# Group-normalised dynamic depthwise convolutions around one dense convolution on signs

A Trainium2 kernel in raw Bass, and a series of changes to it. Each change is traced through the code, then its result is given.

For each of eight samples the kernel runs three depthwise layers whose taps come from a small network on group statistics, with one dense layer between the first and second. PE accumulates depthwise and dense products in `acc`; ScalarE and `DVE` evict them; SP, Pool and ScalarE move halos, signs and dense results by DMA. The dense layer turns `y` into signs in the `stage` buffers, writes them to `signs`, reloads them per window, sends results through `d_stage` and `dense_out`, and adds twelve pieces from three `d_in` slots back into `y`. The buffers `halo`, `stage`, `sign_in`, `d_stage`, `d_in` and two of the three `ahead` slots share bytes of one `arena`. Explicit semaphores with counts per sample, pair, batch or slot order every engine and every reuse of those bytes.

## The inputs

The reference program's inputs, by name, type and shape:

~~~text
x: float32 [8, 32, 384, 384]
L0_conv_w1: float32 [32, 128]
L0_conv_b1: float32 [128]
L0_conv_w2: float32 [128, 288]
L0_conv_b2: float32 [288]
L1_conv_W: float32 [32, 32, 3, 3]
L2_conv_w1: float32 [32, 128]
L2_conv_b1: float32 [128]
L2_conv_w2: float32 [128, 288]
L2_conv_b2: float32 [288]
L3_conv_w1: float32 [32, 128]
L3_conv_b1: float32 [128]
L3_conv_w2: float32 [128, 288]
L3_conv_b2: float32 [288]
~~~

## The kernel

This version passes the check below. Parts that the changes do not touch are left out, as marked.

~~~python
from contextlib import ExitStack
import numpy as np
import concourse.bass as bass
from concourse import mybir
from concourse.alu_op_type import AluOpType as ALU
ACT = mybir.ActivationFunctionType
AX = mybir.AxisListType
F32 = mybir.dt.float32
F16 = mybir.dt.float16
BF16 = mybir.dt.bfloat16
F8 = mybir.dt.float8e4
U8 = mybir.dt.uint8
B, C, H, W = 8, 32, 384, 384
HID = 128
TAPS = 9
S = 16
R = 8
CH = 1
P = S * CH * R
HV = C // CH
G = H // R
WS = W // S
N = G * WS
THIRDS = 3
KN = N // THIRDS
LAYERS = 4
DENSE = 1
DEPTHWISE = [0, 2, 3]
ND = len(DEPTHWISE)
GN_EPS = 1e-5
PAIRS = C // 2
STEP_MEANS, STEP_VAR, STEP_TAPS = PAIRS - 4, PAIRS - 3, PAIRS - 2
AHEAD_FIRST = 4
AHEAD_ACT = [(AHEAD_FIRST + i, i % 2) for i in range(PAIRS)]
AHEAD_WITH = [2, 6, 9, 13]
AHEAD_DVE = [(AHEAD_FIRST + PAIRS + n, 2) for n in range(len(AHEAD_WITH))]
AHEAD_LATE = [(AHEAD_FIRST + PAIRS + len(AHEAD_WITH) + n, (0, 2, 1)[n % 3]) for n in range(8)]
AHEAD = AHEAD_ACT + AHEAD_DVE + AHEAD_LATE
AHEAD_SLOTS = 3
LATE_WITH = [0, 1, 2, 4, 5, 6, 8, 9]
ARRIVE_WITH = 10
DVE_AHEAD = C - len(AHEAD_ACT)
LOAD_WITH = [g + (3 if 2 * g < AHEAD_FIRST else 7) for g in range(PAIRS)]
BATCH_PAIRS = 2
BATCHES = PAIRS // BATCH_PAIRS
BATCH_CH = 2 * BATCH_PAIRS
HALO_SLOTS = 3
W_CHUNKS = 2
TOP, BOTTOM, LEFT, RIGHT, CORNERS, ONES_ROW = 0, 16, 32, 40, 48, 52
HALF = P // 2
SP_COPIES = 8
POOL_COPIES = 8
SUBS = 32
WINDOWS = 6
WROWS = G // WINDOWS
WN = WROWS * WS
PITCH = WS + 1
PLANE = (WROWS + 2) * PITCH
STAGED = (G + 2) * PITCH
GROUPS = 4
D_SLOTS = 3
D_HALVES = 2
D_CH = C // D_HALVES
A_HALO = 0
A_W = A_HALO + HALO_SLOTS * BATCH_PAIRS * N * 4
A_STAGE = A_W + W_CHUNKS * (BATCH_CH + BATCH_PAIRS) * P * 4
A_END = A_STAGE + 2 * (BATCH_CH * STAGED + 4)
SIGN_BYTES = SUBS * PLANE + 64
A_SIGN = 0
A_DSTAGE = A_SIGN + 2 * SIGN_BYTES
A_D = A_DSTAGE + SUBS * WN * 2
A_DENSE_END = A_D + D_SLOTS * D_CH * WN * 2
ARENA = max(A_END, A_DENSE_END)
STAGE_BYTES = BATCH_CH * STAGED + 4
C_ONES = 0
C_SEL = C_ONES + P
C_OUTSIDE = C_SEL + ND * P
C_INSIDE = C_OUTSIDE + 4
C_DENSE = C_INSIDE + 4
C_MASKS = C_DENSE + 16 * TAPS
C_KEPT = C_DENSE
M_TY, M_TX = 3 * R, 3 * 4
M_BAND = 2 * (M_TY + M_TX) + 1
MASKS = M_BAND + 2 * P
C_ALL = C_MASKS + MASKS
# ... lines 86 to 149 left out
def act_channels(s, li):
    if li == 0:
        return [c for c in range(C) if c % BATCH_CH < 2] if s == 0 else [c for c, _ in AHEAD_ACT]
    return []
def dve_channels(s, li):
    if li == 0:
        return [c for c in range(C) if c % BATCH_CH >= 2] if s == 0 else []
    return list(range(C))
def stat_count(channels, s, li):
    return sum(len(channels(t, m)) for t in range(s + 1) for m in range(ND) if (t, m) <= (s, li))
def evictor(d, g, k):
    return "dve" if d % ND == 0 and k != 1 else "act"
def conv_preact_kernel(nc, x, w1, b1, w2, b2, w_dense, consts, out):
    ctx = ExitStack()
    with ctx:
        def sb(name, shape, dt):
            return ctx.enter_context(nc.sbuf_tensor(name, shape, dt))
        def sem(name):
            return ctx.enter_context(nc.semaphore(name))
# ... lines 169 to 198 left out
        acc = ctx.enter_context(nc.psum_tensor("acc", [P, 8, 512], F32))
        signs = nc.dram_tensor("signs", [P, C, STAGED // 2], F16, kind="Internal").ap()
        dense_out = nc.dram_tensor("dense_out", [WINDOWS, P, C, WN], F16, kind="Internal").ap()
        def part(start, size, dt):
            return arena[:, start // 4:(start + size) // 4].bitcast(dt)
        halo = arena[:, A_HALO // 4:A_W // 4].rearrange("p (k q n) -> p k q n", k=HALO_SLOTS, q=BATCH_PAIRS)
        w_all = arena[:, A_W // 4:A_STAGE // 4]
        w_center = w_all[:, 0:W_CHUNKS * BATCH_CH * P].rearrange("p (k c m) -> p k c m", k=W_CHUNKS, c=BATCH_CH)
        w_halo = w_all[:, W_CHUNKS * BATCH_CH * P:].rearrange("p (k q m) -> p k q m", k=W_CHUNKS, q=BATCH_PAIRS)
        ahead = [part(A_STAGE + k * N * 4, N * 4, F32) for k in range(2)] + [dense_stats[:].rearrange("p c w s -> p (c w s)")]
        stage_bytes = part(A_STAGE, 2 * STAGE_BYTES, F8)
        stage = [stage_bytes[:, k * STAGE_BYTES:k * STAGE_BYTES + BATCH_CH * STAGED]
                 .rearrange("p (c g w) -> p c g w", c=BATCH_CH, w=PITCH) for k in range(2)]
        sign_in = [part(A_SIGN + k * SIGN_BYTES, SIGN_BYTES, F8) for k in range(2)]
        sign_pairs = [part(A_SIGN + k * SIGN_BYTES, SIGN_BYTES, F16) for k in range(2)]
        d_stage = part(A_DSTAGE, SUBS * WN * 2, F16).rearrange("p (u n) -> p u n", u=SUBS)
        d_in = part(A_D, D_SLOTS * D_CH * WN * 2, F16).rearrange("p (k c n) -> p k c n", k=D_SLOTS, c=D_CH)
        raw = dense_stats[:].rearrange("p c w s -> p (c w s)")[:, 0:C * TAPS]
        raw_masks = arena[:, A_STAGE // 4:A_STAGE // 4 + MASKS]
        dense_taps = arena[:, A_END // 4:A_END // 4 + 16 * TAPS]
        ones = cst[:, C_ONES:C_ONES + P]
        ps_gmean = acc[:, 6, 0:C]
        ps_half = acc[:, 6, C:2 * C]
        ps_var = acc[:, 6, 2 * C:3 * C]
        ps_sign = acc[:, 6, 3 * C:3 * C + PAIRS * THIRDS].rearrange("p (g k) -> p g k", k=THIRDS)
        ps_taps = acc[:, 7, 0:C * TAPS]
# ... lines 225 to 264 left out
        neg_seen = sem("neg_seen")
        sign_ready = sem("sign_ready")
        sign_out = [sem(f"sign_out{k}") for k in range(2)]
        sign_loaded = [sem(f"sign_loaded{k}") for k in range(2)]
        dense_full = sem("dense_full")
        dense_seen = sem("dense_seen")
        d_written = [sem(f"d_written{k}") for k in range(2)]
        d_loaded = [sem(f"d_loaded{k}") for k in range(D_SLOTS)]
        d_added = sem("d_added")
        d_added_last = sem("d_added_last")
        dve_link = sem("dve_link")
        act_link = sem("act_link")
        pool_link = sem("pool_link")
        LINEAR = [(TOP, S, 7, R, -WS), (BOTTOM, S, 0, R, WS), (LEFT, R, (S - 1) * R, 1, -1), (RIGHT, R, 0, 1, 1)]
        CORNER = [(CORNERS, 1, P - 1, 1, -WS - 1), (CORNERS + 1, 1, R - 1, 1, -WS + 1),
                  (CORNERS + 2, 1, (S - 1) * R, 1, WS - 1), (CORNERS + 3, 1, 0, 1, WS + 1)]
        def copy_halo(eng, kinds, bt, done):
            slot, first = bt % HALO_SLOTS, bt % BATCHES * BATCH_CH
            d = bt // BATCHES
            of = x[d // ND].rearrange("p c g w -> p c (g w)") if d % ND == 0 else y
            for row, n, source, step, move in kinds:
                size = N - abs(move)
                d0, s0 = max(-move, 0), max(move, 0)
                for odd in range(2):
                    at = odd * HALF + row
                    eng.dma_start(
                        halo[at:at + n, slot, :, d0:d0 + size],
                        of[source:source + (n - 1) * step + 1:step, first + odd:first + odd + 3:2, s0:s0 + size])\
                        .then_inc(done[slot], 16)
        def wait_evicted(eng, pairs):
            for k in range(THIRDS):
                eng.wait_ge(acc_free[k], pairs)
        def wait_ahead(eng, s, entry):
            slot = entry[1]
            order = [e for e in AHEAD if e[1] == slot]
            eng.wait_ge(ahead_in[slot], 16 * (s * len(order) + order.index(entry) + 1))
        def load(eng, s, g):
            at = slice(2 * g, 2 * g + 2)
            eng.dma_start(y[:, at, :].rearrange("p c n -> p (c n)"),
                          x[s, :, at].rearrange("p c g w -> p (c g w)")).then_inc(loaded[g], 16)
        def store(eng, s, g):
            wait_evicted(eng, (s * ND + ND - 1) * PAIRS + g + 1)
            at = slice(2 * g, 2 * g + 2)
            eng.dma_start(out[s, :, at].rearrange("p c g w -> p (c g w)"),
                          y[:, at, :].rearrange("p c n -> p (c n)")).then_inc(stored[g], 16)
        def load_next(eng, s, g):
            eng.wait_ge(stored[g], 16 * (s + 1))
            load(eng, s + 1, g)
        def load_ahead(eng, s, entry):
            if s < B - 1:
                c, slot = entry
                order = [e for e in AHEAD if e[1] == slot]
                at = order.index(entry)
                if at > 0 and order[at - 1] in AHEAD_ACT:
                    eng.wait_ge(act_stat, stat_count(act_channels, s, 0) + AHEAD_ACT.index(order[at - 1]) + 1)
                elif at > 0:
                    eng.wait_ge(dve_ahead, s * DVE_AHEAD + (AHEAD_DVE + AHEAD_LATE).index(order[at - 1]) + 1)
                eng.dma_start(ahead[slot], x[s + 1, :, c].rearrange("p g w -> p (g w)")).then_inc(ahead_in[slot], 16)
        def wait_halo_source(eng, bt):
            d, b = bt // BATCHES, bt % BATCHES
            s, li = d // ND, d % ND
            if bt >= HALO_SLOTS:
                eng.wait_ge(acc_full[THIRDS - 1], 2 * BATCH_PAIRS * (bt - HALO_SLOTS + 1))
            if li == 1:
                eng.wait_ge(d_added, (s + 1) * (WINDOWS * D_HALVES - 1))
                eng.wait_ge(d_added_last, s + 1)
                eng.wait_ge(ring_ready, s + 1)
            elif li == 2:
                wait_evicted(eng, (d - 1) * PAIRS + (b + 1) * BATCH_PAIRS)
        block = ctx.enter_context(nc.Block())
        @block.sync
        def _(sp):
            def halos(bt):
                wait_halo_source(sp, bt)
                copy_halo(sp, LINEAR, bt, halo_sides)
            def write_signs(s, b):
                sp.wait_ge(sign_ready, s * PAIRS + (b + 1) * BATCH_PAIRS)
                first = A_STAGE + (b % 2) * STAGE_BYTES
                src = part(first, STAGE_BYTES, F16)[:, 0:BATCH_CH * STAGED // 2]
                for a in range(2):
                    to = signs[a * 64:(a + 1) * 64, b * BATCH_CH:(b + 1) * BATCH_CH, :]
                    sp.dma_start(to.rearrange("(i j) c n -> j i (c n)", j=S), src[a:P:2, :])\
                        .then_inc(sign_out[b % 2], 16)
            def load_signs(s, w):
                done = s * WINDOWS + w
                if w >= 2:
                    sp.wait_ge(dense_full, 4 * GROUPS * (done - 1))
                for a in range(2):
                    for b in range(2):
                        q, p2 = 64 * a + 32 * b, 64 * a + b
                        sp.dma_start(
                            sign_pairs[w % 2][q:q + 32, 0:SUBS * PLANE // 2].rearrange("p (u n) -> p u n", u=SUBS),
                            signs[p2:p2 + 63:2, :, w * WROWS * PITCH // 2:(w * WROWS * PITCH + PLANE) // 2]
                            .rearrange("u c n -> c u n")).then_inc(sign_loaded[w % 2], 16)
            def load_dense(s, w):
                for k in range(2):
                    sp.wait_ge(d_written[k], 64 * (s * WINDOWS + w + 1))
                for half in range(D_HALVES):
                    n = w * D_HALVES + half
                    if n >= D_SLOTS:
                        sp.wait_ge(d_added, s * (WINDOWS * D_HALVES - 1) + n - D_SLOTS + 1)
                    for a in range(2):
                        src = dense_out[w, a * 64:(a + 1) * 64, half * D_CH:(half + 1) * D_CH, :]
                        sp.dma_start(d_in[a:P:2, n % D_SLOTS].rearrange("p c n -> p (c n)"),
                                     src.rearrange("(i j) c n -> j i (c n)", j=S)).then_inc(d_loaded[n % D_SLOTS], 16)
            for g in range(PAIRS):
                load(sp, 0, g)
            sp.wait_ge(cleared, 3)
            for bt in range(HALO_SLOTS):
                halos(bt)
            for s in range(B):
                first = s * ND * BATCHES
                for b in range(BATCHES):
                    if b + HALO_SLOTS < BATCHES:
                        halos(first + b + HALO_SLOTS)
                    write_signs(s, b)
                sp.wait_ge(acc_full[THIRDS - 1], 2 * (s * ND + 1) * PAIRS)
                for k in range(2):
                    sp.wait_ge(sign_out[k], 16 * 2 * (BATCHES // 2) * (s + 1))
                load_signs(s, 0)
                load_signs(s, 1)
                for w in range(WINDOWS):
                    if w + 2 < WINDOWS:
                        load_signs(s, w + 2)
                    load_dense(s, w)
# ... lines 390 to 393 left out
                for b in range(1, HALO_SLOTS):
                    halos(first + b)
                sp.wait_ge(means_ready, s * ND + 2)
                load_ahead(sp, s, AHEAD_DVE[0])
                for b in range(BATCHES):
# ... lines 399 to 416 left out
            for g in range(PAIRS):
                sp.wait_ge(stored[g], 16 * B)
        @block.gpsimd
        def _(pool):
            nc.gpsimd.memset(arena[:, A_HALO // 4:A_W // 4], 1.0).then_inc(cleared, 1)
            nc.gpsimd.memset(arena[:, A_W // 4:A_STAGE // 4], 0.0).then_inc(cleared, 1)
            nc.gpsimd.memset(b2_sb[:], 0.0).then_inc(cleared, 1)
            pool.wait_ge(cleared, 3)
            links = [0]
            def clean_stage(s):
                pool.wait_ge(act_stat, stat_count(act_channels, s, 0))
                if s > 0:
                    pool.wait_ge(dve_ahead, s * DVE_AHEAD - AHEAD_FIRST)
                nc.gpsimd.memset(arena[:, A_STAGE // 4:(A_STAGE + 2 * STAGE_BYTES) // 4], 0.0).then_inc(stage_clean, 1)
            def corners(bt):
                wait_halo_source(pool, bt)
                copy_halo(pool, CORNER, bt, halo_corners)
            def border(bt):
                d, b = bt // BATCHES, bt % BATCHES
                slot, turn = bt % HALO_SLOTS, bt // HALO_SLOTS + 1
                pool.wait_ge(fill_ready, d + 1)
                pool.wait_ge(halo_sides[slot], 16 * SP_COPIES * turn)
                pool.wait_ge(halo_corners[slot], 16 * POOL_COPIES * turn)
                for kinds in ((0, 1), (2, 3)):
                    for q in range(BATCH_PAIRS):
                        of = halo[:, slot, q]
                        by_patch = of.rearrange("p (g w) -> p g w", w=WS)
                        strips = (of[:, 0:WS], of[:, N - WS:N], by_patch[:, :, 0], by_patch[:, :, WS - 1])
                        for kind in kinds:
                            pair = b * BATCH_PAIRS + q
                            fix = nc.gpsimd.tensor_scalar(
                                strips[kind], strips[kind], cst[:, C_INSIDE + kind:C_INSIDE + kind + 1],
                                fill[:, d % 2, kind, pair:pair + 1], ALU.mult, ALU.add)
                    if kinds[0] == 0:
                        fix.then_inc(pool_link, 1)
                        links[0] += 1
                        pool.wait_ge(pool_link, links[0])
                fix.then_inc(border_done, 1)
            for bt in range(HALO_SLOTS):
                corners(bt)
            clean_stage(0)
            for s in range(B):
                for li in range(ND):
                    first = (s * ND + li) * BATCHES
                    if li == 1:
                        for n in range(WINDOWS * D_HALVES - 1):
                            w, half = n // D_HALVES, n % D_HALVES
                            uses = s * (WINDOWS * D_HALVES // D_SLOTS) + n // D_SLOTS + 1
                            pool.wait_ge(d_loaded[n % D_SLOTS], 16 * 2 * uses)
                            at = y[:, half * D_CH:(half + 1) * D_CH, w * WN:(w + 1) * WN]
                            nc.gpsimd.tensor_tensor(at, d_in[:, n % D_SLOTS], at, ALU.add).then_inc(d_added, 1)
                        for b in range(HALO_SLOTS):
                            corners(first + b)
                    if li == 1 or s == 0 and li == 0:
                        border(first)
                        border(first + 1)
                    else:
                        border(first + 1)
                    follows = li == 1 or li == 2 and s < B - 1
                    for b in range(BATCHES):
                        if b + HALO_SLOTS < BATCHES or follows:
                            corners(first + b + HALO_SLOTS)
                        if li == 2 and s < B - 1 and b == LATE_WITH[-1] // BATCH_PAIRS + 1:
                            clean_stage(s + 1)
                        if b + 2 < BATCHES or b + 2 == BATCHES and follows:
                            border(first + b + 2)
        @block.scalar
        def _(act):
            act.dma_start(cst[:], consts[:, 0:C_KEPT]).then_inc(params_in, 16)
            act.dma_start(raw_masks, consts[:, C_MASKS:C_ALL]).then_inc(params_in, 16)
            act.dma_start(dense_taps, consts[:, C_DENSE:C_MASKS]).then_inc(params_in, 16)
            with nc.allow_non_contiguous_dma(reason="once, 16 KB each"):
                for n in range(ND):
                    act.dma_start(w1_sb[:, n, :], w1[n].rearrange("c m -> m c")).then_inc(params_in, 16)
                    act.dma_start(w2_sb[:, n, :], w2[n]).then_inc(params_in, 16)
                    act.dma_start(b1_sb[:, n:n + 1], b1[n].rearrange("(m a) -> m a", a=1)).then_inc(params_in, 16)
# ... lines 493 to 498 left out
            def link(ins):
                ins.then_inc(act_link, 1)
                links[0] += 1
                act.wait_ge(act_link, links[0])
            def channel_stats(c, src, scaled):
                link(nc.scalar.activation(scaled, src, ACT.Identity, scale=1.0 / N, accum_out=agg_x[:, c, 0:1]))
                nc.scalar.activation(scaled, scaled, ACT.Square, bias=agg_x[:, c, 0:1], scale=-float(N),
                                     accum_out=agg_x[:, c, 1:2]).then_inc(act_stat, 1)
            def ahead_stats(s, i):
                c, slot = AHEAD_ACT[i]
                wait_ahead(act, s, AHEAD_ACT[i])
                channel_stats(c, ahead[slot], ahead[slot])
            def root(d):
                act.wait_ge(var_ready, d + 1)
                nc.scalar.activation(std[:], var[:], ACT.Sqrt).then_inc(std_ready, 1)
            def evict(d, g):
                for k in range(THIRDS):
                    if evictor(d, g, k) == "act":
                        act.wait_ge(acc_full[k], 2 * (d * PAIRS + g + 1))
                        nc.scalar.activation(
                            y[:, 2 * g:2 * g + 2, k * KN:(k + 1) * KN], acc[:, 2 * k:2 * k + 2, 0:KN], ACT.Identity,
                            accum_out=sums[:, g, k:k + 1] if d % ND == 0 else None).then_inc(acc_free[k], 1)
            def pair_signs(s, g):
                act.wait_ge(neg_sum_ready, s * PAIRS + g + 1)
                nc.scalar.activation(neg_parts[:], ps_sign[:, g, :], ACT.Identity, scale=-1.0 / N,
                                     accum_out=neg_mean[:, g:g + 1]).then_inc(neg_seen, 1)
                act.wait_ge(neg_seen, s * PAIRS + g + 1)
                b = g // BATCH_PAIRS
                if g % BATCH_PAIRS == 0:
                    act.wait_ge(stage_clean, s + 1)
                    if s * BATCHES + b >= 2:
                        act.wait_ge(sign_out[b % 2], 16 * 2 * ((s * BATCHES + b) // 2))
                for c in range(2):
                    to = stage[b % 2][:, g % BATCH_PAIRS * 2 + c, 1:1 + G, 0:WS]
                    last = nc.scalar.activation(to, y[:, 2 * g + c, :].rearrange("p (g w) -> p g w", w=WS),
                                                ACT.Sign, bias=neg_mean[:, g:g + 1], saturate=False)
                last.then_inc(sign_ready, 1)
            def dense(s):
                for w in range(WINDOWS):
                    for bi in range(GROUPS):
                        n = (s * WINDOWS + w) * GROUPS + bi
                        half = bi // 2
                        if bi % 2 == 0:
                            act.wait_ge(d_written[half], 64 * (s * WINDOWS + w))
                        for part_ in range(2):
                            act.wait_ge(dense_full, 4 * n + 2 * (part_ + 1))
                            bank = 4 * (n % 2) + 2 * part_
                            to = d_stage[:, bi * 8 + part_ * 4:bi * 8 + part_ * 4 + 4, :]
                            nc.scalar.activation(to.rearrange("p u n -> p (u n)"), acc[:, bank:bank + 2, 0:KN],
                                                 ACT.Copy).then_inc(dense_seen, 1)
                        if bi % 2 == 1:
                            act.wait_ge(dense_seen, 2 * (n + 1))
                            for a in range(2):
                                for b in range(2):
                                    q, p2 = 64 * a + 32 * b, 64 * a + b + 32 * half
                                    act.dma_start(
                                        dense_out[w, p2:p2 + 31:2].rearrange("u c n -> c u n"),
                                        d_stage[q:q + 32, half * 16:(half + 1) * 16, :]).then_inc(d_written[half], 16)
                for k in range(2):
                    act.wait_ge(d_written[k], 64 * WINDOWS * (s + 1))
                act.wait_ge(dense_seen, 2 * GROUPS * WINDOWS * (s + 1))
                nc.scalar.activation(arena[:, A_HALO // 4:A_W // 4],
                                     cst[:, 0:1].to_broadcast([P, (A_W - A_HALO) // 4]),
                                     ACT.Identity, scale=float(2 * P)).then_inc(ring_ready, 1)
            act.wait_ge(params_in, 16 * (3 + 4 * ND))
            act.wait_ge(masks_ready, 1)
            for n, c in enumerate(act_channels(0, 0)):
                act.wait_ge(loaded[c // 2], 16)
                channel_stats(c, y[:, c, :], ahead[n % 2])
            root(0)
            for s in range(B):
# ... lines 570 to 593 left out
        def _(dve):
            links = [0]
            def link(ins):
                ins.then_inc(dve_link, 1)
                links[0] += 1
                dve.wait_ge(dve_link, links[0])
            term = dense_stats[:].rearrange("p c w s -> p (c w s)")[:, C * TAPS:2 * C * TAPS]
            raw3 = raw.rearrange("p (o t) -> p o t", t=TAPS)
            term3 = term.rearrange("p (o t) -> p o t", t=TAPS)
            dve.wait_ge(params_in, 16 * (3 + 4 * ND))
            nc.vector.tensor_copy(masks[:], raw_masks[:, 0:M_BAND])
            nc.vector.tensor_copy(near[:].rearrange("p k m -> p (k m)"), raw_masks[:, M_BAND:MASKS])\
                .then_inc(masks_ready, 1)
            nc.vector.memset(acc[:, 7, :], 0.0)
            dve.wait_ge(dense_in, 16 * 4)
            link(nc.vector.tensor_scalar(term, raw, 0.0, None, ALU.is_lt))
            link(nc.vector.scalar_tensor_tensor(raw, raw, 0.0, term, ALU.is_gt, ALU.subtract))
# ... lines 611 to 625 left out
            shift_mask = masks[:, M_BAND - 1:M_BAND]
            def turn(of, src, to, n):
                rows = src.rearrange("p c (y x) -> p c y x", x=3)
                for tx in range(3):
                    link(nc.vector.copy_predicated(
                        to, mask[of][1][:, 4 * tx:4 * tx + 4].unsqueeze(1).unsqueeze(1).to_broadcast([P, n, 3, 4]),
                        rows[:, :, :, tx].unsqueeze(3).to_broadcast([P, n, 3, 4])))
            def by_row(of, src, to, n):
                for ty in range(3):
                    link(nc.vector.copy_predicated(
                        to, mask[of][0][:, ty * R:(ty + 1) * R].unsqueeze(1).unsqueeze(1).to_broadcast([P, n, 4, R]),
                        src[:, :, ty, :].unsqueeze(3).to_broadcast([P, n, 4, R])))
            def by_column(of, src, to, n):
                return nc.vector.tensor_tensor(
                    to.rearrange("p c (a b) -> p c a b", a=4),
                    src.rearrange("p c x i -> p c (x i)").unsqueeze(2).to_broadcast([P, n, 4, 4 * R]),
                    mask[of][2].rearrange("p (a b) -> p a b", a=4).unsqueeze(1).to_broadcast([P, n, 4, 4 * R]), ALU.mult)
# ... lines 643 to 652 left out
            def halo_weights(chunk):
                slot = chunk % W_CHUNKS
                by_row("h", turned_h[:, chunk * BATCH_PAIRS:(chunk + 1) * BATCH_PAIRS], spread_h, BATCH_PAIRS)
                by_column("h", spread_h, w_halo[:, slot], BATCH_PAIRS).then_inc(halo_w_ready, BATCH_PAIRS)
            def channel_stats(c, src, done):
                parts = channel_parts[:, 0:THIRDS, :]
                for k in range(THIRDS):
                    last = nc.vector.bn_stats(parts[:, k, :], src[:, k * KN:(k + 1) * KN])
                link(last)
                both = channel_parts[:, THIRDS, 0:2]
                link(nc.vector.bn_aggr(both, parts.rearrange("p k s -> p (k s)")))
                nc.vector.tensor_copy(agg_x[:, c, 0:1], both[:, 0:1])
                link(nc.vector.tensor_scalar(agg_x[:, c, 1:2], both[:, 1:2], float(N), None, ALU.mult))
                dve.sem_inc(done, 1)
            def ahead_stats(s, entry):
                c, slot = entry
                wait_ahead(dve, s, entry)
                channel_stats(c, ahead[slot], dve_ahead)
            by_tap = ps_taps.rearrange("p (c t) -> p c t", t=TAPS)
            def deviations(d):
                li = d % ND
                of = agg_x if li == 0 else agg
                dve.wait_ge(means_ready, d + 1)
                link(nc.vector.tensor_tensor(newton[:], of[:, :, 0], ps_gmean, ALU.subtract))
                link(nc.vector.tensor_tensor(spread[:], newton[:], newton[:], ALU.mult))
                nc.vector.scalar_tensor_tensor(spread[:], of[:, :, 1], 1.0 if li == 2 else 1.0 / N, spread[:],
                                               ALU.mult, ALU.add).then_inc(spread_ready, 1)
                link(nc.vector.tensor_copy(gmean[:], ps_gmean))
                link(nc.vector.scalar_tensor_tensor(pooled[:], ps_half, 2.0, gmean[:], ALU.mult, ALU.subtract))
                nc.vector.tensor_tensor(
                    fill[:, d % 2], cst[:, C_OUTSIDE:C_OUTSIDE + 4].unsqueeze(2).to_broadcast([P, 4, PAIRS]),
                    gmean[:, 0:C:2].unsqueeze(1).to_broadcast([P, 4, PAIRS]), ALU.mult).then_inc(fill_ready, 1)
            def variances(d):
                dve.wait_ge(group_var_ready, d + 1)
                nc.vector.tensor_scalar(var[:], ps_var, 1.0, GN_EPS, ALU.mult, ALU.add).then_inc(var_ready, 1)
            def hidden_layer(d):
                li = d % ND
                dve.wait_ge(std_ready, d + 1)
                link(nc.vector.reciprocal(rstd[:], std[:]))
                link(nc.vector.scalar_tensor_tensor(newton[:], rstd[:], -0.5, rstd[:], ALU.mult, ALU.mult))
# ... lines 693 to 697 left out
                nc.vector.tensor_scalar(hidden[:], hid_sum[:].to_broadcast([HID, P]), b1_sb[:, li:li + 1], 0.0,
                                        ALU.add, ALU.max).then_inc(hidden_ready, 1)
            def turn_centers(chans):
                n = chans.stop - chans.start
                link(nc.vector.tensor_tensor(taps[:, chans], by_tap[:, chans],
                                             rstd[:, chans].unsqueeze(2).to_broadcast([P, n, TAPS]), ALU.mult))
                link(nc.vector.tensor_scalar(taps[:, chans, TAPS // 2], taps[:, chans, TAPS // 2], 1.0, None, ALU.add))
                turn("c", taps[:, chans], turned_c[:, chans], n)
            def first_centers(d):
                dve.wait_ge(taps_ready, d + 1)
                turn_centers(slice(0, BATCH_CH))
                center_weights(d, 0, BATCH_PAIRS)
# ... lines 710 to 724 left out
            def evict(d, g):
                li = d % ND
                for k in range(THIRDS):
                    if evictor(d, g, k) == "dve":
                        dve.wait_ge(acc_full[k], 2 * (d * PAIRS + g + 1))
                        at = y[:, 2 * g:2 * g + 2, k * KN:(k + 1) * KN]
                        if li == 0:
                            nc.vector.tensor_scalar(at, acc[:, 2 * k:2 * k + 2, 0:KN], 1.0, None, ALU.mult, ALU.add,
                                                    accum_out=sums[:, g, k:k + 1]).then_inc(acc_free[k], 1)
                        else:
                            nc.vector.tensor_copy(at, acc[:, 2 * k:2 * k + 2, 0:KN]).then_inc(acc_free[k], 1)
            def pair_parts(d, g):
                for k in range(THIRDS):
                    dve.wait_ge(acc_free[k], d * PAIRS + g + 1)
                    for e in range(2):
                        last = nc.vector.bn_stats(pair_stats[:, g % 2, e, k, :], y[:, 2 * g + e, k * KN:(k + 1) * KN])
                return last
            def pair_aggregate(g):
                for e in range(2):
                    last = nc.vector.bn_aggr(agg[:, 2 * g + e, :],
                                             pair_stats[:, g % 2, e].rearrange("p k s -> p (k s)"))
                return last
            def depthwise(d):
# ... lines 748 to 754 left out
                for g in range(PAIRS):
# ... lines 756 to 761 left out
                    evict(d, g)
                    if d % ND == 1 and g > 0:
                        link(pair_parts(d, g - 1))
                        pair_aggregate(g - 1)
                    if li == 1 and s < B - 1 and g in AHEAD_WITH:
                        ahead_stats(s, AHEAD_DVE[AHEAD_WITH.index(g)])
                    if li == 2 and s < B - 1:
                        if g in LATE_WITH:
                            ahead_stats(s, AHEAD_LATE[LATE_WITH.index(g)])
                        elif ARRIVE_WITH <= g < ARRIVE_WITH + AHEAD_FIRST // 2:
                            dve.wait_ge(loaded[g - ARRIVE_WITH], 16 * (s + 2))
                            for c in (2 * (g - ARRIVE_WITH), 2 * (g - ARRIVE_WITH) + 1):
                                channel_stats(c, y[:, c], dve_ahead)
                        if g == STEP_MEANS:
                            deviations(d + 1)
                        if g == STEP_VAR:
                            variances(d + 1)
                            hidden_layer(d + 1)
                        if g == STEP_TAPS:
                            first_centers(d + 1)
                            first_halos()
                if d % ND == 1:
                    link(pair_parts(d, PAIRS - 1))
                    link(pair_aggregate(PAIRS - 1))
                    dve.sem_inc(dve_stat, C)
            def window_stats(w, half):
                for c in range(half * D_CH, (half + 1) * D_CH):
                    last = nc.vector.bn_stats(dense_stats[:, c, w, :], y[:, c, w * WN:(w + 1) * WN])
                return last
            def dense(s):
                adds = WINDOWS * D_HALVES - 1
                for w in range(WINDOWS - 1):
                    for half in range(D_HALVES):
                        dve.wait_ge(d_added, s * adds + w * D_HALVES + half + 1)
                        window_stats(w, half)
                w, n = WINDOWS - 1, WINDOWS * D_HALVES - 1
                dve.wait_ge(d_loaded[n % D_SLOTS], 16 * 2 * (s + 1) * (WINDOWS * D_HALVES // D_SLOTS))
                nc.vector.memset(acc[:, 7, C * TAPS:C * TAPS + (BATCH_CH + BATCH_PAIRS) * 4 * R], 0.0)
                at = y[:, D_CH:C, w * WN:(w + 1) * WN]
                nc.vector.tensor_tensor(at, d_in[:, n % D_SLOTS], at, ALU.add).then_inc(d_added_last, 1)
                dve.wait_ge(d_added_last, s + 1)
                window_stats(w, 1)
                dve.wait_ge(d_added, (s + 1) * adds)
                link(window_stats(w, 0))
                of = dense_stats[:].rearrange("p c w (e k) -> p c (w e) k", k=3)
                means, spreads = of[:, :, :, 1], of[:, :, :, 2]
                mean, spread_of = agg[:, :, 0], agg[:, :, 1]
                link(nc.vector.tensor_reduce(mean, means, AX.X, ALU.add))
                link(nc.vector.tensor_scalar(mean, mean, 1.0 / (2 * WINDOWS), None, ALU.mult))
                link(nc.vector.tensor_tensor(means, means, mean.unsqueeze(2).to_broadcast([P, C, 2 * WINDOWS]),
                                             ALU.subtract))
                link(nc.vector.scalar_tensor_tensor(means, means, float(WN // 2), means, ALU.mult, ALU.mult))
                link(nc.vector.tensor_tensor(spreads, spreads, means, ALU.add))
                link(nc.vector.tensor_reduce(spread_of, spreads, AX.X, ALU.add))
                dve.sem_inc(dve_stat, C)
            for c in dve_channels(0, 0):
                dve.wait_ge(loaded[c // 2], 16)
                channel_stats(c, y[:, c], dve_stat)
            for s in range(B):
# ... lines 821 to 825 left out
        def _(pe):
            pe.wait_ge(setup_done, 2)
            def both(src):
                pairs = src.rearrange("p (g e) -> p g e", e=2)
                return [pairs[:, :, e].unsqueeze(2).to_broadcast([P, PAIRS, 2]) for e in range(2)]
            def turn_over(bank, count):
                for _ in range(count):
                    nc.tensor.matmul(acc[:, bank, 0:KN], ones, cst[:, C_SEL:C_SEL + KN], start=True, stop=True)
            def group_sums(to, src):
                for e, cols in enumerate(both(src)):
                    last = nc.tensor.matmul(to, ones, cols, start=e == 0, stop=e == 1)
                return last
# ... lines 838 to 846 left out
            def group_variances(d):
                pe.wait_ge(spread_ready, d + 1)
                pe.wait_ge(fill_ready, d + 1)
                group_sums(ps_var, spread[:]).then_inc(group_var_ready, 1)
            def tap_products(d):
                li = d % ND
                nc.tensor.matmul(ps_taps, cst[:, C_SEL + li * P:C_SEL + (li + 1) * P], b2_sb[:], start=True, stop=False)
                pe.wait_ge(hidden_ready, d + 1)
                nc.tensor.matmul(ps_taps, hidden[:], w2_sb[:, li, :], start=False, stop=True).then_inc(taps_ready, 1)
            def sign_sums(s, g, rows, first, last):
                ins = nc.tensor.matmul(ps_sign[:, g, :], ones[rows], sums[rows, g, :], start=first, stop=last)
                ins.then_inc(neg_sum_ready if last else sign_half, 1)
            def sign_wait(s, g):
                wait_evicted(pe, s * ND * PAIRS + g + 1)
                if s * PAIRS + g > 0:
                    pe.wait_ge(neg_seen, s * PAIRS + g)
            def depthwise(d):
                s, li = d // ND, d % ND
                if d == 0 or li > 0:
                    if li == 1:
                        pe.wait_ge(d_added_last, s + 1)
                        turn_over(0, 12)
                    elif li == 2:
# ... lines 870 to 881 left out
                for g in range(PAIRS):
# ... lines 883 to 886 left out
                    if li == 0:
                        pe.wait_ge(loaded[g], 16 * (s + 1))
                    def half_centers(turn, k):
                        for half in range(2):
# ... lines 891 to 895 left out
                    def first_half(k):
                        if n > 0:
                            pe.wait_ge(acc_free[k], n)
                        half_centers(0, k)
                    def second_half(k):
                        pe.wait_ge(half_added[k], 4 * n + 2)
                        half_centers(1, k)
# ... lines 903 to 937 left out
            def source(w, bi, bj, count, di, dj):
                row, col = bi + di, bj + dj
                up, left = row // GROUPS, col // 8
                at = ((row % GROUPS) * 8 + col % 8) * PLANE + (1 + up) * PITCH + left
                planes = sign_in[w % 2][:, at:at + count * PLANE].rearrange("p (u n) -> p u n", u=count)
                return planes[:, :, 0:WROWS * PITCH].rearrange("p u (g w) -> p u g w", w=PITCH)[:, :, :, 0:WS]
            def dense(s):
                for k in range(THIRDS):
                    pe.wait_ge(acc_free[k], (s * ND + 1) * PAIRS)
                pe.wait_ge(neg_seen, (s + 1) * PAIRS)
                for w in range(WINDOWS):
                    pe.wait_ge(sign_loaded[w % 2], 64 * (s * (WINDOWS // 2) + w // 2 + 1))
                    for bi in range(GROUPS):
                        n = (s * WINDOWS + w) * GROUPS + bi
                        if n >= 2:
                            pe.wait_ge(dense_seen, 2 * (n - 1))
                        first = 4 * (n % 2)
                        for t in range(4):
                            for kind in range(3):
                                for a in range(2):
                                    for b in range(2):
                                        di = (1 if a else -1) if kind != 1 else 0
                                        dj = (1 if b else -1) if kind != 0 else 0
                                        at = slice(64 * a + 32 * b, 64 * a + 32 * b + 32)
                                        split = t == 0 and dj < 0 or t == 3 and dj > 0
                                        for u in range(2) if split else (0,):
                                            count = 1 if split else 2
                                            nc.tensor.matmul(
                                                acc[at, first + t, u * WN:(u + count) * WN], wd_side[:, a, b, kind, :],
                                                source(w, bi, 2 * t + u, count, di, dj), start=kind == 0, stop=False)
                        for t in range(4):
                            nc.tensor.matmul(acc[:, first + t, 0:KN], wd_center[:], source(w, bi, 2 * t, 2, 0, 0),
                                             start=False, stop=True).then_inc(dense_full, 1)
# ... lines 971 to 975 left out
def kernel(**inputs):
    import concourse.bacc as bacc
    from concourse.bass_utils import run_bass_kernel_spmd
    def lay(a):
        return np.ascontiguousarray(a)
# ... lines 981 to 988 left out
    aps = {name: nc.dram_tensor(name, a.shape, mybir.dt.from_np(a.dtype), kind="ExternalInput").ap()
           for name, a in arrays.items()}
    out = nc.dram_tensor("out", (B, P, HV, G, WS), F32, kind="ExternalOutput").ap()
# ... lines 992 to 997 left out
~~~

## The check

Each version is built for the chip and then run in the instruction-level simulator with its race detector on. The run must end, and the outputs must be finite and agree with the reference within bounds. A version can fail by a data race (a PSUM bank conflict among them), a semaphore race, a deadlock, NaN or inf, wrong values, a read of memory that it has not written, or a refusal by the build. The simulator fills memory that was never written with NaN and refuses most reads of bytes that still belong to an earlier tile.

## Change 1, to the kernel above

~~~diff
--- before.py
+++ after.py
@@ -61,6 +61,9 @@
 D_SLOTS = 3
 D_HALVES = 2
 D_CH = C // D_HALVES
+D_LAST = WINDOWS * D_HALVES - 1
+D_BY_DVE = [D_LAST - 4, D_LAST - 2]
+D_BY_POOL = [n for n in range(D_LAST) if n not in D_BY_DVE]
 A_HALO = 0
 A_W = A_HALO + HALO_SLOTS * BATCH_PAIRS * N * 4
 A_STAGE = A_W + W_CHUNKS * (BATCH_CH + BATCH_PAIRS) * P * 4
@@ -271,6 +274,7 @@
         d_written = [sem(f"d_written{k}") for k in range(2)]
         d_loaded = [sem(f"d_loaded{k}") for k in range(D_SLOTS)]
         d_added = sem("d_added")
+        d_added_dve = sem("d_added_dve")
         d_added_last = sem("d_added_last")
         dve_link = sem("dve_link")
         act_link = sem("act_link")
@@ -320,14 +324,28 @@
                 elif at > 0:
                     eng.wait_ge(dve_ahead, s * DVE_AHEAD + (AHEAD_DVE + AHEAD_LATE).index(order[at - 1]) + 1)
                 eng.dma_start(ahead[slot], x[s + 1, :, c].rearrange("p g w -> p (g w)")).then_inc(ahead_in[slot], 16)
+        def wait_added(eng, s, n):
+            if n in D_BY_DVE:
+                eng.wait_ge(d_added_dve, s * len(D_BY_DVE) + D_BY_DVE.index(n) + 1)
+            else:
+                eng.wait_ge(d_added, s * (len(D_BY_POOL) + 1) + D_BY_POOL.index(n) + 1)
+        def wait_all_added(eng, s):
+            eng.wait_ge(d_added, (s + 1) * (len(D_BY_POOL) + 1))
+            eng.wait_ge(d_added_dve, (s + 1) * len(D_BY_DVE))
+            eng.wait_ge(d_added_last, s + 1)
+        def add_dense(n, first, count):
+            w, half = n // D_HALVES, n % D_HALVES
+            at = y[:, half * D_CH + first:half * D_CH + first + count, w * WN:(w + 1) * WN]
+            return at, d_in[:, n % D_SLOTS, first:first + count]
+        def wait_dense_loaded(eng, s, n):
+            eng.wait_ge(d_loaded[n % D_SLOTS], 16 * 2 * (s * (WINDOWS * D_HALVES // D_SLOTS) + n // D_SLOTS + 1))
         def wait_halo_source(eng, bt):
             d, b = bt // BATCHES, bt % BATCHES
             s, li = d // ND, d % ND
             if bt >= HALO_SLOTS:
                 eng.wait_ge(acc_full[THIRDS - 1], 2 * BATCH_PAIRS * (bt - HALO_SLOTS + 1))
             if li == 1:
-                eng.wait_ge(d_added, (s + 1) * (WINDOWS * D_HALVES - 1))
-                eng.wait_ge(d_added_last, s + 1)
+                wait_all_added(eng, s)
                 eng.wait_ge(ring_ready, s + 1)
             elif li == 2:
                 wait_evicted(eng, (d - 1) * PAIRS + (b + 1) * BATCH_PAIRS)
@@ -362,7 +380,7 @@
                 for half in range(D_HALVES):
                     n = w * D_HALVES + half
                     if n >= D_SLOTS:
-                        sp.wait_ge(d_added, s * (WINDOWS * D_HALVES - 1) + n - D_SLOTS + 1)
+                        wait_added(sp, s, n - D_SLOTS)
                     for a in range(2):
                         src = dense_out[w, a * 64:(a + 1) * 64, half * D_CH:(half + 1) * D_CH, :]
                         sp.dma_start(d_in[a:P:2, n % D_SLOTS].rearrange("p c n -> p (c n)"),
@@ -459,12 +477,10 @@
                 for li in range(ND):
                     first = (s * ND + li) * BATCHES
                     if li == 1:
-                        for n in range(WINDOWS * D_HALVES - 1):
-                            w, half = n // D_HALVES, n % D_HALVES
-                            uses = s * (WINDOWS * D_HALVES // D_SLOTS) + n // D_SLOTS + 1
-                            pool.wait_ge(d_loaded[n % D_SLOTS], 16 * 2 * uses)
-                            at = y[:, half * D_CH:(half + 1) * D_CH, w * WN:(w + 1) * WN]
-                            nc.gpsimd.tensor_tensor(at, d_in[:, n % D_SLOTS], at, ALU.add).then_inc(d_added, 1)
+                        for n in D_BY_POOL + [D_LAST]:
+                            wait_dense_loaded(pool, s, n)
+                            to, add = add_dense(n, *((0, D_CH) if n < D_LAST else (D_CH // 2, D_CH // 2)))
+                            nc.gpsimd.tensor_tensor(to, add, to, ALU.add).then_inc(d_added, 1)
                         for b in range(HALO_SLOTS):
                             corners(first + b)
                     if li == 1 or s == 0 and li == 0:
@@ -784,25 +800,35 @@
                     link(pair_parts(d, PAIRS - 1))
                     link(pair_aggregate(PAIRS - 1))
                     dve.sem_inc(dve_stat, C)
-            def window_stats(w, half):
-                for c in range(half * D_CH, (half + 1) * D_CH):
+            def window_stats(w, chans):
+                for c in chans:
                     last = nc.vector.bn_stats(dense_stats[:, c, w, :], y[:, c, w * WN:(w + 1) * WN])
                 return last
             def dense(s):
-                adds = WINDOWS * D_HALVES - 1
-                for w in range(WINDOWS - 1):
-                    for half in range(D_HALVES):
-                        dve.wait_ge(d_added, s * adds + w * D_HALVES + half + 1)
-                        window_stats(w, half)
-                w, n = WINDOWS - 1, WINDOWS * D_HALVES - 1
-                dve.wait_ge(d_loaded[n % D_SLOTS], 16 * 2 * (s + 1) * (WINDOWS * D_HALVES // D_SLOTS))
+                for n in range(D_LAST - 1):
+                    w, half = n // D_HALVES, n % D_HALVES
+                    if n + 1 in D_BY_DVE:
+                        half = 1
+                        n += 1
+                        wait_dense_loaded(dve, s, n)
+                        to, add = add_dense(n, 0, D_CH)
+                        nc.vector.tensor_tensor(to, add, to, ALU.add).then_inc(d_added_dve, 1)
+                    elif n in D_BY_DVE:
+                        half = 0
+                        n -= 1
+                    wait_added(dve, s, n)
+                    window_stats(w, range(half * D_CH, (half + 1) * D_CH))
+                w = WINDOWS - 1
+                wait_dense_loaded(dve, s, D_LAST)
                 nc.vector.memset(acc[:, 7, C * TAPS:C * TAPS + (BATCH_CH + BATCH_PAIRS) * 4 * R], 0.0)
-                at = y[:, D_CH:C, w * WN:(w + 1) * WN]
-                nc.vector.tensor_tensor(at, d_in[:, n % D_SLOTS], at, ALU.add).then_inc(d_added_last, 1)
+                to, add = add_dense(D_LAST, 0, D_CH // 2)
+                nc.vector.tensor_tensor(to, add, to, ALU.add).then_inc(d_added_last, 1)
                 dve.wait_ge(d_added_last, s + 1)
-                window_stats(w, 1)
-                dve.wait_ge(d_added, (s + 1) * adds)
-                link(window_stats(w, 0))
+                window_stats(w, range(D_CH, D_CH + D_CH // 2))
+                wait_added(dve, s, D_LAST - 1)
+                window_stats(w, range(D_CH))
+                wait_all_added(dve, s)
+                link(window_stats(w, range(D_CH + D_CH // 2, C)))
                 of = dense_stats[:].rearrange("p c w (e k) -> p c (w e) k", k=3)
                 means, spreads = of[:, :, :, 1], of[:, :, :, 2]
                 mean, spread_of = agg[:, :, 0], agg[:, :, 1]
~~~

The change splits the dense adds: `DVE` takes the pieces in `D_BY_DVE` and half of the channels of `D_LAST`, Pool takes the rest, and waits go through `wait_added` and `wait_all_added`. Two things are to be checked: whether the reordered loop in `dense` adds and measures every window half exactly once, and whether each reuse of a `d_in` slot waits for the engine that read it.

`D_LAST` is 11, `D_BY_DVE` is [7, 9] and `D_BY_POOL` is 0 to 6, 8 and 10. Pool adds those nine pieces whole, then channels 24 to 31 of piece 11. `DVE` adds 7, 9 and channels 16 to 23 of piece 11. Its loop runs `n` from 0 to 9: at 6 and 8 it adds and measures 7 and 9, at 7 and 9 it steps back to measure 6 and 8. After the loop come channels 16 to 23, piece 10 and channels 24 to 31. Every half is added once and measured once, behind its own wait.

Loads 3 to 11 wait for pieces 0 to 8. Load 10 refills slot 1, last read by `DVE` for piece 7, and waits on `d_added_dve`. The others wait for `d_added` at 1 to 8 within the sample. Pool's queue is strict FIFO (the Trainium skill, "PSUM — Partial Sum Buffer"), so each value covers the piece named. Slots 0, 1 and 2 end with pieces 9, 10 and 11, and layer 1's halo copies pass `wait_all_added`, whose ten, two and one per sample match the increments.

Verdict: it passes the check.

Result: the version passed the check.

## Change 2, on top of change 1

~~~diff
--- before.py
+++ after.py
@@ -477,10 +477,12 @@
                 for li in range(ND):
                     first = (s * ND + li) * BATCHES
                     if li == 1:
-                        for n in D_BY_POOL + [D_LAST]:
-                            wait_dense_loaded(pool, s, n)
-                            to, add = add_dense(n, *((0, D_CH) if n < D_LAST else (D_CH // 2, D_CH // 2)))
-                            nc.gpsimd.tensor_tensor(to, add, to, ALU.add).then_inc(d_added, 1)
+                        for n in range(WINDOWS * D_HALVES - 1):
+                            w, half = n // D_HALVES, n % D_HALVES
+                            uses = s * (WINDOWS * D_HALVES // D_SLOTS) + n // D_SLOTS + 1
+                            pool.wait_ge(d_loaded[n % D_SLOTS], 16 * 2 * uses)
+                            at = y[:, half * D_CH:(half + 1) * D_CH, w * WN:(w + 1) * WN]
+                            nc.gpsimd.tensor_tensor(at, d_in[:, n % D_SLOTS], at, ALU.add).then_inc(d_added, 1)
                         for b in range(HALO_SLOTS):
                             corners(first + b)
                     if li == 1 or s == 0 and li == 0:
~~~

The change replaces Pool's loop over `D_BY_POOL + [D_LAST]` with a loop over all pieces below `D_LAST`, each added over `D_CH` channels. Two things are to be checked: whether every piece of `d_in`, including the last half of `D_LAST`, is added into `y` exactly once, and whether the per-sample count of `d_added` matches what `wait_added` and `wait_all_added` expect.

Pool now runs `n` from 0 to 10, each over all `D_CH` channels. `DVE` still adds pieces 7 and 9 in its own loop, and channels 16 to 23 of piece 11. Pieces 7 and 9 thus enter `y` twice, and Pool's step for channels 24 to 31 of piece 11 is gone.

Piece 7 is met first: slot 1, window 3, channels 16 to 31. In sample 0 `DVE` waits for `d_loaded[1]` at 32 * 3 = 96, then reads and writes that block of `y`. Pool waits for the same 96 on the same semaphore, then reads and writes the same block. Neither wait involves the other engine's add: `d_added_dve` is raised by `DVE`, but Pool's loop waits on `d_loaded` alone. The two read-modify-writes are unordered, so Pool's read of `y` races with `DVE`'s write.

The counts break just after. `d_added` grows by 11 a sample where `wait_all_added` expects 10, and `wait_added` for piece 8 asks for 8, which Pool now reaches with piece 7. Pieces 0 to 6 still match, so the race on piece 7 comes first.

Verdict: it fails with a data race.

Result: the version failed with a data race.

~~~text
RaceCondition: Single-core race (core 0)
READ(y) without proper synchronization with prior op WRITE(y) which is DVE instruction #376, but this READ is only synchronized with DVE instructions through #279.
Prior Instruction I-14008 : DVE TensorTensor wait:S[d_loaded1]>=96 out=[dt.float32@y_set+19008:[[36864, 128], [1152, 16], [1, 192]]] in=[dt.float16@arena_set+17280:[[23424, 128], [1, 3072]], dt.float32@y_set+19008:[[36864, 128], [1152, 16], [1, 192]]] op=AluOpType.add  update:S[d_added_dve]++1
Current Instruction I-3625 :  PL TensorTensor wait:S[d_loaded1]>=96 out=[dt.float32@y_set+19008:[[36864, 128], [1152, 16], [1, 192]]] in=[dt.float16@arena_set+17280:[[23424, 128], [1, 3072]], dt.float32@y_set+19008:[[36864, 128], [1152, 16], [1, 192]]] op=AluOpType.add  update:S[d_added]++1
~~~

## Change 3, on top of change 1

~~~diff
--- before.py
+++ after.py
@@ -30,15 +30,15 @@
 GN_EPS = 1e-5
 PAIRS = C // 2
 STEP_MEANS, STEP_VAR, STEP_TAPS = PAIRS - 4, PAIRS - 3, PAIRS - 2
-AHEAD_FIRST = 4
+AHEAD_FIRST = 8
 AHEAD_ACT = [(AHEAD_FIRST + i, i % 2) for i in range(PAIRS)]
 AHEAD_WITH = [2, 6, 9, 13]
 AHEAD_DVE = [(AHEAD_FIRST + PAIRS + n, 2) for n in range(len(AHEAD_WITH))]
-AHEAD_LATE = [(AHEAD_FIRST + PAIRS + len(AHEAD_WITH) + n, (0, 2, 1)[n % 3]) for n in range(8)]
+AHEAD_LATE = [(AHEAD_FIRST + PAIRS + len(AHEAD_WITH) + n, (0, 2, 1)[n % 3]) for n in range(4)]
 AHEAD = AHEAD_ACT + AHEAD_DVE + AHEAD_LATE
 AHEAD_SLOTS = 3
-LATE_WITH = [0, 1, 2, 4, 5, 6, 8, 9]
-ARRIVE_WITH = 10
+LATE_WITH = [0, 1, 2, 4]
+ARRIVE_WITH = [7, 8, 10, 11]
 DVE_AHEAD = C - len(AHEAD_ACT)
 LOAD_WITH = [g + (3 if 2 * g < AHEAD_FIRST else 7) for g in range(PAIRS)]
 BATCH_PAIRS = 2
@@ -355,14 +355,6 @@
             def halos(bt):
                 wait_halo_source(sp, bt)
                 copy_halo(sp, LINEAR, bt, halo_sides)
-            def write_signs(s, b):
-                sp.wait_ge(sign_ready, s * PAIRS + (b + 1) * BATCH_PAIRS)
-                first = A_STAGE + (b % 2) * STAGE_BYTES
-                src = part(first, STAGE_BYTES, F16)[:, 0:BATCH_CH * STAGED // 2]
-                for a in range(2):
-                    to = signs[a * 64:(a + 1) * 64, b * BATCH_CH:(b + 1) * BATCH_CH, :]
-                    sp.dma_start(to.rearrange("(i j) c n -> j i (c n)", j=S), src[a:P:2, :])\
-                        .then_inc(sign_out[b % 2], 16)
             def load_signs(s, w):
                 done = s * WINDOWS + w
                 if w >= 2:
@@ -395,7 +387,6 @@
                 for b in range(BATCHES):
                     if b + HALO_SLOTS < BATCHES:
                         halos(first + b + HALO_SLOTS)
-                    write_signs(s, b)
                 sp.wait_ge(acc_full[THIRDS - 1], 2 * (s * ND + 1) * PAIRS)
                 for k in range(2):
                     sp.wait_ge(sign_out[k], 16 * 2 * (BATCHES // 2) * (s + 1))
@@ -449,6 +440,14 @@
             def corners(bt):
                 wait_halo_source(pool, bt)
                 copy_halo(pool, CORNER, bt, halo_corners)
+            def write_signs(s, b):
+                pool.wait_ge(sign_ready, s * PAIRS + (b + 1) * BATCH_PAIRS)
+                first = A_STAGE + (b % 2) * STAGE_BYTES
+                src = part(first, STAGE_BYTES, F16)[:, 0:BATCH_CH * STAGED // 2]
+                for a in range(2):
+                    to = signs[a * 64:(a + 1) * 64, b * BATCH_CH:(b + 1) * BATCH_CH, :]
+                    nc.gpsimd.dma_start(to.rearrange("(i j) c n -> j i (c n)", j=S), src[a:P:2, :])\
+                        .then_inc(sign_out[b % 2], 16)
             def border(bt):
                 d, b = bt // BATCHES, bt % BATCHES
                 slot, turn = bt % HALO_SLOTS, bt // HALO_SLOTS + 1
@@ -490,12 +489,16 @@
                         border(first + 1)
                     follows = li == 1 or li == 2 and s < B - 1
                     for b in range(BATCHES):
+                        if li == 0 and b > 0:
+                            write_signs(s, b - 1)
                         if b + HALO_SLOTS < BATCHES or follows:
                             corners(first + b + HALO_SLOTS)
                         if li == 2 and s < B - 1 and b == LATE_WITH[-1] // BATCH_PAIRS + 1:
                             clean_stage(s + 1)
                         if b + 2 < BATCHES or b + 2 == BATCHES and follows:
                             border(first + b + 2)
+                    if li == 0:
+                        write_signs(s, BATCHES - 1)
         @block.scalar
         def _(act):
             act.dma_start(cst[:], consts[:, 0:C_KEPT]).then_inc(params_in, 16)
@@ -784,9 +787,10 @@
                     if li == 2 and s < B - 1:
                         if g in LATE_WITH:
                             ahead_stats(s, AHEAD_LATE[LATE_WITH.index(g)])
-                        elif ARRIVE_WITH <= g < ARRIVE_WITH + AHEAD_FIRST // 2:
-                            dve.wait_ge(loaded[g - ARRIVE_WITH], 16 * (s + 2))
-                            for c in (2 * (g - ARRIVE_WITH), 2 * (g - ARRIVE_WITH) + 1):
+                        elif g in ARRIVE_WITH:
+                            pair = ARRIVE_WITH.index(g)
+                            dve.wait_ge(loaded[pair], 16 * (s + 2))
+                            for c in (2 * pair, 2 * pair + 1):
                                 channel_stats(c, y[:, c], dve_ahead)
                         if g == STEP_MEANS:
                             deviations(d + 1)
~~~

The change raises `AHEAD_FIRST` to 8, shortens `AHEAD_LATE` to four entries, makes `ARRIVE_WITH` a list, and moves `write_signs` from the SP queue to Pool's. Two things are to be checked: whether Pool's wait on `sign_ready` in `write_signs` never precedes a border or corner that those signs need, and whether `clean_stage` waits for the `dve_ahead` count that ends the stage slots' use.

In layer 0 Pool's iteration `b`, from 1 on, opens with `write_signs(s, b - 1)`, which waits for `sign_ready` at `16 * s + 2 * b`, the signs through batch `b - 1`. By then Pool has issued `corners` through batch `b + 2` and `border` through batch `b + 1`, as far as the layer has batches. ScalarE's `pair_signs` for batch `b - 1` needs `sign_out` of batch `b - 3`, whose DMAs Pool issued in iteration `b - 2`. The final `write_signs(s, BATCHES - 1)` follows every border of the layer. All that these signs need stands ahead of the wait.

Channels 8 to 23 are in `AHEAD_ACT`, 24 to 27 in `AHEAD_DVE`, 28 to 31 in `AHEAD_LATE`, and the four `ARRIVE_WITH` pairs give 0 to 7. `DVE` raises `dve_ahead` four times in layer 1, four times at steps 0, 1, 2 and 4 of layer 2, then eight times for arrivals. `clean_stage(s + 1)` asks for 16 * (s + 1) - 8 = 16 * s + 8, exactly the last late entry. Pool waits there at `b` = 3 with `border(first + 4)` issued; step 4 belongs to batch 2, so the count is reached.

Verdict: it passes the check.

Result: the version passed the check.

## Change 4, on top of change 3

~~~diff
--- before.py
+++ after.py
@@ -30,7 +30,7 @@
 GN_EPS = 1e-5
 PAIRS = C // 2
 STEP_MEANS, STEP_VAR, STEP_TAPS = PAIRS - 4, PAIRS - 3, PAIRS - 2
-AHEAD_FIRST = 8
+AHEAD_FIRST = 4
 AHEAD_ACT = [(AHEAD_FIRST + i, i % 2) for i in range(PAIRS)]
 AHEAD_WITH = [2, 6, 9, 13]
 AHEAD_DVE = [(AHEAD_FIRST + PAIRS + n, 2) for n in range(len(AHEAD_WITH))]
~~~

The change sets `AHEAD_FIRST` back to 4 while `AHEAD_LATE`, `LATE_WITH` and `ARRIVE_WITH` keep their four entries. Two things are to be checked: whether `AHEAD` and the `ARRIVE_WITH` pairs together give every channel of the next sample its statistics in `agg_x`, and whether `dve_ahead` can reach the threshold in `clean_stage` without needing Pool work queued behind that wait.

`AHEAD_ACT` now names channels 4 to 19, `AHEAD_DVE` 20 to 23, and `AHEAD_LATE`, still four entries, 24 to 27. `ARRIVE_WITH` still has four steps, so `DVE` measures pairs 0 to 3, channels 0 to 7, on arrival. Channels 4 to 7 are measured twice, to the same mean and N times variance; channels 28 to 31 are in none of the four sets. For sample 0, `act_channels(0, 0)` and `dve_channels(0, 0)` cover all 32, so `agg_x[:, 28:32]` is finite and keeps sample 0's statistics. `deviations` reads the whole of `agg_x` for layer 0 of samples 1 to 7. The last two channel pairs are normalised with another image's mean and variance, and the dense layer carries the error into other channels.

`dve_ahead` still rises 4 + 4 + 8 = 16 times a sample. `clean_stage(s + 1)` asks for 16 * s + 12, reached with pair 1 at step 8, in batch 4. Pool waits at `b` = 3, after issuing `border(first + 4)` at `b` = 2. The wait ends, and the run delivers finite but wrong outputs.

Verdict: it gives wrong values.

Result: the version gave wrong values.

~~~text
output 0 (8, 32, 384, 384): relative error 4.283e-02 (under 2e-2 is asked for); farthest at (5, 7, 348, 251): -41.553558349609375 for -56.650474548339844
~~~

## Change 5, on top of change 3

~~~diff
--- before.py
+++ after.py
@@ -62,6 +62,7 @@
 D_HALVES = 2
 D_CH = C // D_HALVES
 D_LAST = WINDOWS * D_HALVES - 1
+D_ACT = 12
 D_BY_DVE = [D_LAST - 4, D_LAST - 2]
 D_BY_POOL = [n for n in range(D_LAST) if n not in D_BY_DVE]
 A_HALO = 0
@@ -215,6 +216,7 @@
         sign_in = [part(A_SIGN + k * SIGN_BYTES, SIGN_BYTES, F8) for k in range(2)]
         sign_pairs = [part(A_SIGN + k * SIGN_BYTES, SIGN_BYTES, F16) for k in range(2)]
         d_stage = part(A_DSTAGE, SUBS * WN * 2, F16).rearrange("p (u n) -> p u n", u=SUBS)
+        d_scratch = part(A_DSTAGE, D_ACT * WN * 4, F32).rearrange("p (c n) -> p c n", c=D_ACT)
         d_in = part(A_D, D_SLOTS * D_CH * WN * 2, F16).rearrange("p (k c n) -> p k c n", k=D_SLOTS, c=D_CH)
         raw = dense_stats[:].rearrange("p c w s -> p (c w s)")[:, 0:C * TAPS]
         raw_masks = arena[:, A_STAGE // 4:A_STAGE // 4 + MASKS]
@@ -276,6 +278,7 @@
         d_added = sem("d_added")
         d_added_dve = sem("d_added_dve")
         d_added_last = sem("d_added_last")
+        d_act_stats = sem("d_act_stats")
         dve_link = sem("dve_link")
         act_link = sem("act_link")
         pool_link = sem("pool_link")
@@ -576,6 +579,18 @@
                 for k in range(2):
                     act.wait_ge(d_written[k], 64 * WINDOWS * (s + 1))
                 act.wait_ge(dense_seen, 2 * GROUPS * WINDOWS * (s + 1))
+                w = WINDOWS - 2
+                wait_added(act, s, w * D_HALVES)
+                for c in range(D_ACT):
+                    last = nc.scalar.activation(d_scratch[:, c], y[:, c, w * WN:(w + 1) * WN], ACT.Identity,
+                                                scale=1.0 / WN, accum_out=dense_stats[:, c, w, 1:2])
+                link(last)
+                for c in range(D_ACT):
+                    last = nc.scalar.activation(d_scratch[:, c], y[:, c, w * WN:(w + 1) * WN], ACT.Square,
+                                                bias=dense_stats[:, c, w, 1:2], scale=-1.0,
+                                                accum_out=dense_stats[:, c, w, 2:3])
+                last.then_inc(d_act_stats, 1)
+                act.wait_ge(d_act_stats, s + 1)
                 nc.scalar.activation(arena[:, A_HALO // 4:A_W // 4],
                                      cst[:, 0:1].to_broadcast([P, (A_W - A_HALO) // 4]),
                                      ACT.Identity, scale=float(2 * P)).then_inc(ring_ready, 1)
@@ -821,7 +836,7 @@
                         half = 0
                         n -= 1
                     wait_added(dve, s, n)
-                    window_stats(w, range(half * D_CH, (half + 1) * D_CH))
+                    window_stats(w, range(D_ACT if n == (WINDOWS - 2) * D_HALVES else half * D_CH, (half + 1) * D_CH))
                 w = WINDOWS - 1
                 wait_dense_loaded(dve, s, D_LAST)
                 nc.vector.memset(acc[:, 7, C * TAPS:C * TAPS + (BATCH_CH + BATCH_PAIRS) * 4 * R], 0.0)
@@ -833,6 +848,9 @@
                 window_stats(w, range(D_CH))
                 wait_all_added(dve, s)
                 link(window_stats(w, range(D_CH + D_CH // 2, C)))
+                dve.wait_ge(d_act_stats, s + 1)
+                nc.vector.memset(dense_stats[:, 0:D_ACT, w - 1, 5], 0.0)
+                link(nc.vector.tensor_copy(dense_stats[:, 0:D_ACT, w - 1, 4], dense_stats[:, 0:D_ACT, w - 1, 1]))
                 of = dense_stats[:].rearrange("p c w (e k) -> p c (w e) k", k=3)
                 means, spreads = of[:, :, :, 1], of[:, :, :, 2]
                 mean, spread_of = agg[:, :, 0], agg[:, :, 1]
~~~

The change has ScalarE compute window statistics for `D_ACT` channels through `d_scratch`, waiting on `d_act_stats` before the ring fill, while `DVE` skips those channels and completes their fields. Two things are to be checked: whether `dense_stats` fields 1, 2, 4 and 5 combine to the right mean and variance, and whether every access to `d_scratch` is ordered against `d_stage` and the halo fill sharing its bytes.

The combining code reads fields 1 and 4 as means and 2 and 5 as squared sums, each half weighted `WN // 2` = 96. For channels 0 to 11 of window 4, Identity sums y / 192 into field 1, the window mean m. Square with bias m and `scale=-1.0` sums (m - y)² over all 192 elements into field 2. After `dve.wait_ge(d_act_stats, s + 1)`, `DVE` clears field 5 and copies m to field 4. Two weights of 96 make the needed 192, and field 2 is the whole spread. `DVE` itself measures only 12 to 15 of that half.

`d_scratch` takes 9216 of `d_stage`'s 12288 bytes, from byte 16128, inside the fill's 27648. ScalarE has first waited for `d_written` at 384 * (s + 1) and for every `dense_seen`, so staging and its DMAs are over. `wait_added` at 10 * s + 8 puts Pool's add of piece 8 before the reads. `link(last)` separates Identity from Square. ScalarE's queue is strict FIFO (the Trainium skill, "PSUM — Partial Sum Buffer"), so `act.wait_ge(d_act_stats, s + 1)` covers all twelve Squares before the fill.

Verdict: it passes the check.

Result: the version passed the check.

## Change 6, on top of change 3

~~~diff
--- before.py
+++ after.py
@@ -372,7 +372,7 @@
                 for half in range(D_HALVES):
                     n = w * D_HALVES + half
                     if n >= D_SLOTS:
-                        wait_added(sp, s, n - D_SLOTS)
+                        sp.wait_ge(d_added, s * (WINDOWS * D_HALVES - 1) + n - D_SLOTS + 1)
                     for a in range(2):
                         src = dense_out[w, a * 64:(a + 1) * 64, half * D_CH:(half + 1) * D_CH, :]
                         sp.dma_start(d_in[a:P:2, n % D_SLOTS].rearrange("p c n -> p (c n)"),
~~~

The change replaces `wait_added` in `load_dense` with a direct wait on `d_added`, counted at `WINDOWS * D_HALVES - 1` per sample. Two things are to be checked: whether `d_added` can reach each awaited value before the load that follows the wait, in every sample, and whether a `d_in` slot last read by the `DVE` add is free when SP reloads it.

In the version it starts from, Pool raises `d_added` ten times a sample, for pieces 0 to 6, 8, 10 and 11 in that order. The new wait asks for 11 * s + n - 2. In sample 0 loads 3 to 11 ask for 1 to 9, all reachable; the ninth comes from piece 10, loaded before the wait of load 11. In sample 1 load 10 asks for 19. Sample 0's ten plus pieces 0 to 6 and 8 make 18, and the nineteenth is the add of piece 10 itself, which needs that load. SP and Pool would block each other there, but sample 0 fails earlier.

Slot 1 holds piece 7, then piece 10. Piece 7 is in `D_BY_DVE`: `DVE` reads the slot once `d_loaded[1]` is 96 and raises `d_added_dve`. Load 10 of sample 0 asks `d_added` for 8. Pool's eighth increment is piece 8, in slot 2, which waits for its own load and for nothing from `DVE`. SP can therefore refill slot 1 while `DVE` still reads piece 7: an unordered write against a read of `arena`.

Verdict: it fails with a data race.

Result: the version failed with a data race.

~~~text
RaceCondition: Single-core race (core 0)
WRITE(arena) without proper synchronization with prior op READ(arena) which is DVE instruction #376, but this WRITE is only synchronized with DVE instructions through #279. The current op is SDMA packets on HWDGE queue of SP (qSPDynamicHW) engines 0,1,2,3,4,5,6,7,8,9,10,11,12,13,14,15 (#124 on engine 0).
Prior Instruction I-13936 : DVE TensorTensor wait:S[d_loaded1]>=96 out=[dt.float32@y_set+19008:[[36864, 128], [1152, 16], [1, 192]]] in=[dt.float16@arena_set+17280:[[23424, 128], [1, 3072]], dt.float32@y_set+19008:[[36864, 128], [1152, 16], [1, 192]]] op=AluOpType.add  update:S[d_added_dve]++1
[cut]
~~~
